# Placement of the output accumulation within the Vector engine's software-pipelined attention step

A Trainium2 kernel in raw Bass, reviewed for correctness before it was run.

## The reference

~~~python
import numpy as np
import jax
import jax.numpy as jnp
def _softmax(x, axis=-1):
    return jax.nn.softmax(x, axis=axis)
def _gelu(x):
    return jax.nn.gelu(x, approximate=True)
def _silu(x):
    return jax.nn.silu(x)
def _sigmoid(x):
    return jax.nn.sigmoid(x)
def _layernorm(x, axis=-1, eps=1e-05):
    m = jnp.mean(x, axis=axis, keepdims=True)
    v = jnp.var(x, axis=axis, keepdims=True)
    return (x - m) / jnp.sqrt(v + eps)
def _scatter_add(tgt, idx, src, axis=0):
    return tgt.at[idx].add(src)
def _segment_sum(src, seg, n):
    return jax.ops.segment_sum(src, seg, n)
kernel_name = 'mk_macaron_d1_jaxref_r8_3621d6'
def setup_inputs(seed: int=0):
    np.random.seed(seed)
    _w = jnp.asarray
    def _L0_attn_setup():
        import jax, jax.numpy as jnp
        import numpy as np
        B, N, DE, H, DH = (2, 128, 128, 16, 64)
        DK = H * DH
        MIN_EXP = -30.0
        EPS = 0.0001
        key = jax.random.key(seed)
        ks = jax.random.split(key, 8)
        def g(i, shape, sc=1.0):
            return jax.random.normal(ks[i], shape, jnp.float32) * sc
        freqs = 10000.0 ** (-np.arange(DH // 2, dtype=np.float64) / (DH // 2))
        omega = jnp.asarray(np.tile(freqs[None, :], (H, 1)), jnp.float32)
        return {'x': g(0, (B, N, DE)), 'Wq': g(1, (DE, 2 * DK), 1.0 / np.sqrt(DE)), 'Wk': g(2, (DE, 2 * DK), 1.0 / np.sqrt(DE)), 'Wv': g(3, (DE, 2 * DK), 1.0 / np.sqrt(DE)), 'Wo': g(4, (2 * DK, DE), 1.0 / np.sqrt(2 * DK)), 'omega': omega, 'mu_raw': g(5, (H,)) - 2.0, 'sigma_raw': g(6, (H,)), 'eta_raw': jnp.ones((H,), jnp.float32), 'gamma_raw': jnp.ones((H,), jnp.float32), 'tau': jnp.ones((H,), jnp.float32), 'nu_raw': jnp.ones((H,), jnp.float32) * 4.0}
    _L0_attn_in = _L0_attn_setup()
    def _L0_ffn_setup():
        import jax, jax.numpy as jnp
        import numpy as np
        B, S, D = (4, 256, 128)
        E, K = (8, 2)
        H = 176
        key = jax.random.key(seed)
        kx, kr, k1, k2, k3 = jax.random.split(key, 5)
        s = 0.02
        return {'x': jax.random.normal(kx, (B, S, D), dtype=jnp.float32), 'w_router': jax.random.normal(kr, (E, D), dtype=jnp.float32) * s, 'w1': jax.random.normal(k1, (E, D, H), dtype=jnp.float32) * s, 'w2': jax.random.normal(k2, (E, H, D), dtype=jnp.float32) * s, 'w3': jax.random.normal(k3, (E, D, H), dtype=jnp.float32) * s}
    _L0_ffn_in = _L0_ffn_setup()
    _d = {'L0_attn_x': _L0_attn_in['x'], 'L0_attn_Wq': _L0_attn_in['Wq'], 'L0_attn_Wk': _L0_attn_in['Wk'], 'L0_attn_Wv': _L0_attn_in['Wv'], 'L0_attn_Wo': _L0_attn_in['Wo'], 'L0_attn_omega': _L0_attn_in['omega'], 'L0_attn_mu_raw': _L0_attn_in['mu_raw'], 'L0_attn_sigma_raw': _L0_attn_in['sigma_raw'], 'L0_attn_eta_raw': _L0_attn_in['eta_raw'], 'L0_attn_gamma_raw': _L0_attn_in['gamma_raw'], 'L0_attn_tau': _L0_attn_in['tau'], 'L0_attn_nu_raw': _L0_attn_in['nu_raw'], 'L0_ffn_w_router': _L0_ffn_in['w_router'], 'L0_ffn_w1': _L0_ffn_in['w1'], 'L0_ffn_w2': _L0_ffn_in['w2'], 'L0_ffn_w3': _L0_ffn_in['w3']}
    _x0 = _d['L0_attn_x']
    _d['L0_attn_x'] = jax.random.normal(jax.random.fold_in(jax.random.key(seed), 1), (8, 512, 128), dtype=_x0.dtype)
    del _x0
    return _d
def reference(L0_attn_x, L0_attn_Wq, L0_attn_Wk, L0_attn_Wv, L0_attn_Wo, L0_attn_omega, L0_attn_mu_raw, L0_attn_sigma_raw, L0_attn_eta_raw, L0_attn_gamma_raw, L0_attn_tau, L0_attn_nu_raw, L0_ffn_w_router, L0_ffn_w1, L0_ffn_w2, L0_ffn_w3):
    def _L0_attn_ref(x, Wq, Wk, Wv, Wo, omega, mu_raw, sigma_raw, eta_raw, gamma_raw, tau, nu_raw):
        import jax, jax.numpy as jnp
        import numpy as np
        B, N, DE, H, DH = (2, 128, 128, 16, 64)
        DK = H * DH
        MIN_EXP = -30.0
        EPS = 0.0001
        B_, N_, _ = x.shape
        H_, d_half = omega.shape
        DH_ = 2 * d_half
        DKt = H_ * DH_
        def cproj(W):
            z = x @ W
            D = W.shape[1] // 2
            zc = jax.lax.complex(z[..., :D], z[..., D:])
            return zc.reshape(B_, N_, H_, DH_)
        q, k, v = (cproj(Wq), cproj(Wk), cproj(Wv))
        om = jnp.concatenate([omega, -omega], axis=-1)
        t = jnp.arange(N_, dtype=jnp.float32)
        ang = t[:, None, None] * om[None]
        phase = jax.lax.complex(jnp.cos(ang), jnp.sin(ang))
        qr = q * phase[None]
        kr = k * phase[None]
        mu = jax.nn.sigmoid(mu_raw) + EPS
        dt = jnp.abs(t[:, None] - t[None, :])
        E = jnp.exp(jnp.clip(-mu[:, None, None] * dt[None], MIN_EXP, 0.0))
        s = jnp.einsum('bihd,bjhd->bhij', qr, jnp.conj(kr)).real
        qn = (q.real ** 2 + q.imag ** 2).sum(-1).transpose(0, 2, 1)
        kn = (k.real ** 2 + k.imag ** 2).sum(-1).transpose(0, 2, 1)
        sigma_sq = jax.nn.softplus(sigma_raw)
        eta_sq = jax.nn.softplus(eta_raw)
        gamma_sq = jax.nn.softplus(gamma_raw)
        V = (sigma_sq / (2.0 * mu))[:, None, None] * (1.0 - E * E) + (eta_sq + gamma_sq)[:, None, None]
        maha = jnp.maximum(qn[..., None] + (E * E)[None] * kn[:, :, None, :] - 2.0 * E[None] * s, 0.0) / V[None]
        nu = jax.nn.softplus(nu_raw)
        coef = (-0.5 * tau * (nu + DH_))[None, :, None, None]
        logits = coef * jnp.log1p(maha / nu[None, :, None, None]) - 0.5 * DH_ * jnp.log(V)[None]
        causal = t[:, None] >= t[None, :]
        logits = jnp.where(causal[None, None], logits, -jnp.inf)
        A = jax.nn.softmax(logits, axis=-1)
        out = jnp.einsum('bhij,bjhd->bihd', A.astype(v.dtype), v)
        y = jnp.concatenate([out.real.reshape(B_, N_, DKt), out.imag.reshape(B_, N_, DKt)], axis=-1)
        return y @ Wo
    def _L0_ffn_ref(x, w_router, w1, w2, w3):
        import jax, jax.numpy as jnp
        import numpy as np
        B, S, D = (4, 256, 128)
        E, K = (8, 2)
        H = 176
        bsz, seqlen, dim = x.shape
        xf = x.reshape(-1, dim)
        scores = jax.nn.softmax(xf @ w_router.T, axis=-1)
        expert_weights, expert_indices = jax.lax.top_k(scores, K)
        h = jax.nn.silu(jnp.einsum('td,edh->eth', xf, w1)) * jnp.einsum('td,edh->eth', xf, w3)
        y = jnp.einsum('eth,ehd->etd', h, w2)
        y_t = jnp.swapaxes(y, 0, 1)
        sel = jnp.take_along_axis(y_t, expert_indices[:, :, None], axis=1)
        out = jnp.sum(expert_weights[:, :, None] * sel, axis=1)
        return out.reshape(bsz, seqlen, dim)
    x = L0_attn_x
    x = x + 0.5 * _L0_ffn_ref(_layernorm(x, axis=-1), L0_ffn_w_router, L0_ffn_w1, L0_ffn_w2, L0_ffn_w3)
    x = x + _L0_attn_ref(_layernorm(x, axis=-1), L0_attn_Wq, L0_attn_Wk, L0_attn_Wv, L0_attn_Wo, L0_attn_omega, L0_attn_mu_raw, L0_attn_sigma_raw, L0_attn_eta_raw, L0_attn_gamma_raw, L0_attn_tau, L0_attn_nu_raw)
    x = x + 0.5 * _L0_ffn_ref(_layernorm(x, axis=-1), L0_ffn_w_router, L0_ffn_w1, L0_ffn_w2, L0_ffn_w3)
    return x
_drawn_inputs = setup_inputs
def setup_inputs(seed=0):
    import zlib
    import numpy as np
    out = dict(_drawn_inputs(seed))
    spreads = {'L0_attn_eta_raw': (1.0, 0.6),
     'L0_attn_gamma_raw': (1.0, 0.6),
     'L0_attn_tau': (1.0, 0.2),
     'L0_attn_nu_raw': (4.0, 0.6)}
    factors = {'L0_ffn_w_router': 8.0, 'L0_ffn_w1': 8.0, 'L0_ffn_w2': 8.0, 'L0_ffn_w3': 8.0}
    for name, (base, spread) in spreads.items():
        noise = np.random.default_rng([zlib.crc32(name.encode()), seed]).standard_normal(out[name].shape)
        drawn = base * np.exp(spread * noise) if base else spread * noise
        out[name] = jnp.asarray(drawn.astype(out[name].dtype))
    for name, factor in factors.items():
        out[name] = (out[name] * factor).astype(out[name].dtype)
    return out
~~~

## The kernel before

This version passed the check below.

Parts that the change does not touch are left out, as marked.

~~~python
from contextlib import ExitStack
from types import SimpleNamespace
import numpy as np
import concourse.bass as bass
from concourse import mybir
F32 = mybir.dt.float32
F32R = mybir.dt.float32r
ALU = mybir.AluOpType
ACT = mybir.ActivationFunctionType
AX = mybir.AxisListType
P = 128
D = 128
B, N = 8, 512
TILES = N // P
TT = B * TILES
H, DH = 16, 64
NE, FH = 8, 176
HC = NE * FH // P
LN_EPS = 1e-5
MU_EPS = 1e-4
MIN_EXP = -30.0
MASKED = -1e18
COEF_MIN = 1e-20
LOWEST = -3.0e38
OFF = {0: 0, 2: 128, 3: 512, 1: 1024}
ORDER = (0, 2, 3, 1)
SW = 1280
(NEG_MU, NEG_A, A_PLUS_B, LAM_SCALE, NEG_LN_NU, INV_COEF, COEF, NEG_NU_A, NU_AB, U_MIN) = range(10)
NPAR = 10
TWO_PI_HI, TWO_PI_MID = 6.28125, 0.0019350051879882812
TWO_PI_LO = float(2 * np.pi - TWO_PI_HI - TWO_PI_MID)
ROUND_MAGIC = 12582912.0
PI_BELOW = 3.1415925
# ... lines 34 to 42 left out
def setup_phase(nc, s):
    with ExitStack() as ctx:
        sb = lambda name, shape, dt=F32: ctx.enter_context(nc.sbuf_tensor(name, shape, dt))
        sem = lambda name: ctx.enter_context(nc.semaphore(name))
# ... lines 47 to 224 left out
def norm_phase(nc, s, tag, route):
    with ExitStack() as ctx:
        sb = lambda name, shape, dt=F32: ctx.enter_context(nc.sbuf_tensor(f"{name}_{tag}", shape, dt))
        sem = lambda name: ctx.enter_context(nc.semaphore(f"{name}_{tag}"))
# ... lines 229 to 354 left out
def ffn_phase(nc, s, tag, last_phase):
    with ExitStack() as ctx:
        sb = lambda name, shape, dt=F32: ctx.enter_context(nc.sbuf_tensor(f"{name}_{tag}", shape, dt))
        sem = lambda name: ctx.enter_context(nc.semaphore(f"{name}_{tag}"))
# ... lines 359 to 375 left out
        SLOTS = 2 * HC
# ... lines 377 to 488 left out
def attention_phase(nc, s):
    PAIRS = H * B
    with ExitStack() as ctx:
        sb = lambda name, shape, dt=F32: ctx.enter_context(nc.sbuf_tensor(name, shape, dt))
        sem = lambda name: ctx.enter_context(nc.semaphore(name))
# ... lines 494 to 522 left out
        S = SimpleNamespace(**{n: sem(n) for n in names.split()})
# ... lines 524 to 556 left out
                    sp.dma_start(sin[par][rows, :], s.trig_d[which, h]).then_inc(trig_in[par], 16)
            load(0, 0)
            with nc.sync.Fori(0, H // 2 - 1) as i:
                load(i, 1)
                load(i, 2)
            load(H // 2 - 1, 1)
        @block.tensor
        def _(pe):
            def a_step(i, k, end):
                n = i * 16 + k
                out, score, proj = stages(k, end)
                if score:
                    m, par, b = n + 1, ((k + 1) // B) % 2, (k + 1) % B
                    head = i * 2 + (k + 1) // B
                    wait(pe, S.rot_done, m + 1)
                    wait(pe, S.es_done, m)
                    wait(pe, S.qn_done, m + 1)
                    r = rot[(k + 1) % 2]
                    for I in ORDER:
                        last = pe.matmul(s.pS[:, OFF[I]:OFF[I] + (I + 1) * P], r[:, I * P:(I + 1) * P],
                                         r[:, N:N + (I + 1) * P], start=True, stop=True)
                    last.then_inc(S.s_done, 1)
                    wait(pe, S.norm_done, m + 1)
                    wo = tuple(w[:, bass.ds(head * P, P)] for w in s.wp)
                    for J in range(TILES):
                        t = slice((b * TILES + J) * P, (b * TILES + J + 1) * P)
                        last = mm3(pe, s.p5[:, J * P:(J + 1) * P], (s.xT[0][:, t], s.xT[1][:, t]), wo, True, True)
                    last.then_inc(S.v_done, 1)
                if k >= -3 and not (end and k + 3 >= 16):
                    q, par, b = n + 3, ((k + 3) // B) % 2, (k + 3) % B
                    head = i * 2 + (k + 3) // B
                    wait(pe, S.w_hi, head + 1)
                    wait(pe, S.w_lo, head + 1)
                    wait(pe, S.swap_done, q)
                    toks = slice(b * N, (b + 1) * N)
                    for j in range(2):
                        last = mm3(pe, s.pQK[:, j * N:(j + 1) * N],
                                   tuple(w[:, j * P:(j + 1) * P] for w in wqk[par]),
                                   (s.xT[0][:, toks], s.xT[1][:, toks]), True, True)
                    last.then_inc(S.qk_done, 1)
                c = n + 2
                if out:
                    def turn(r):
                        wait(pe, S.trc_done, n * 3 + r)
                        for col in range(r * N, min((r + 1) * N, SW), P):
                            last = pe.transpose(s.p6[:, col - r * N:col - r * N + P], z[:, col:col + P], s.ident[:])
                        last.then_inc(S.tr_done, 1)
                    def average(tiles):
                        for I in tiles:
                            for J in range(I + 1):
                                last = pe.matmul(s.p7[:, I * P:(I + 1) * P],
                                                 probT[:, OFF[I] + J * P:OFF[I] + (J + 1) * P],
                                                 val[k % 2][:, J * P:(J + 1) * P], start=(J == 0), stop=(J == I))
                        return last
                    wait(pe, S.exp_done, n + 1)
                    turn(0)
                    turn(1)
                    wait(pe, S.val_done, n + 1)
                    wait(pe, S.acc_done, n)
                    average((0, 2))
                    turn(2)
                if proj:
                    wait(pe, S.sq_done, c + 1)
                    wait(pe, S.es_done, n + 2)
                    for I in range(TILES):
                        last = pe.matmul(s.pS[:, SW + I:SW + I + 1], squares[:, I * P:(I + 1) * P],
                                         s.ones[:, 0:1], start=True, stop=True)
                    last.then_inc(S.q2_done, 1)
                    wait(pe, S.val_done, n + 2)
                    pe.matmul(s.p5[:], s.ones[:], squares[:, N:2 * N], start=True, stop=True).then_inc(S.kn_done, 1)
                if out:
                    wait(pe, S.trc_done, n * 3 + 2)
                    average((3,))
                    wait(pe, S.trc_done, n * 3 + 3)
                    average((1,)).then_inc(S.av_done, 1)
            steps(nc.tensor, a_step)
        @block.scalar
        def _(a):
            def build(i, off):
                h, par = i * 2 + off, off % 2
                a.wait_ge(S.w_in, h * 16 + 16)
                wait(a, S.qk_done, (i * 2 + off - 1) * B)
                a.activation(wqk[par][0][:], wqk_raw[:], ACT.Copy).then_inc(S.w_hi, 1)
                a.wait_ge(S.arg_done, h + 1)
                a.activation(decay[par][:], decay[par][:], ACT.Exp).then_inc(S.decay_done, 1)
                a.wait_ge(S.decay_done, h + 1)
                wait(a, S.ek_done, (i * 2 + off - 1) * B)
                a.activation(decay2[par][:], decay[par][:], ACT.Square).then_inc(S.decay2_done, 1)
                a.wait_ge(S.decay2_done, h + 1)
                a.activation(lam[par][:], decay2[par][:], ACT.Ln, bias=hp[par][:, A_PLUS_B:A_PLUS_B + 1],
                             scale=hp[par][:, NEG_A:NEG_A + 1]).then_inc(S.lnv_done, 1)
            def square(c):
                wait(a, S.swap_done, c + 1)
                wait(a, S.kn_done, c)
                a.activation(squares[:], swapped[:], ACT.Square).then_inc(S.sq_done, 1)
            def a_step(i, k, end):
                n = i * 16 + k
                out, score, proj = stages(k, end)
                if proj:
                    c = n + 2
                    wait(a, S.cos_done, c + 1)
                    wait(a, S.sin_done, c)
                    a.activation(swapped[0:DH, :], s.pQK[DH:P, :], ACT.Copy)
                    a.activation(swapped[DH:P, :], s.pQK[0:DH, :], ACT.Copy).then_inc(S.swap_done, 1)
                if out:
                    a.wait_ge(S.nmax_done, n + 1)
                    for I in ORDER:
                        cols = slice(OFF[I], OFF[I] + (I + 1) * P)
                        last = a.activation(z[:, cols], z[:, cols], ACT.Exp, bias=nmax[:, I:I + 1],
                                            accum_out=rsum[:, k % 2, I:I + 1])
                    last.then_inc(S.exp_done, 1)
                if proj:
                    square(c)
                if out:
                    for r in range(3):
                        a.wait_ge(S.tr_done, n * 3 + r + 1)
                        wait(a, S.av_done, n)
                        w = min(N, SW - r * N)
                        a.activation(probT[:, r * N:r * N + w], s.p6[:, 0:w], ACT.Copy).then_inc(S.trc_done, 1)
                if score:
                    m = n + 1
                    wait(a, S.v_done, m + 1)
                    wait(a, S.av_done, m - 1)
                    a.activation(val[(k + 1) % 2][:], s.p5[:], ACT.Copy).then_inc(S.val_done, 1)
                    wait(a, S.u_done, m + 1)
                    a.activation(u[:], u[:], ACT.Ln).then_inc(S.ln_done, 1)
                if proj:
                    par = ((k + 2) // B) % 2
                    wait(a, S.kn_done, c + 1)
                    wait(a, S.ek_done, c)
                    a.activation(knorm[:], s.p5[:], ACT.Identity,
                                 bias=hp[par][:, NEG_NU_A:NEG_NU_A + 1]).then_inc(S.norm_done, 1)
                if head_built(k, end):
                    build(i, head_built(k, end))
            nc.scalar.preload_act_table_set("natural_log_exp_and_others")
            build(0, 0)
            steps(nc.scalar, a_step)
        @block.gpsimd
        def _(g):
            def build(i, off):
                h, par = i * 2 + off, off % 2
                g.wait_ge(S.lnv_done, h + 1)
                apart(g, S.pool_passed)
                g.tensor_scalar(lam[par][:], lam[par][:], hp[par][:, LAM_SCALE:LAM_SCALE + 1],
                                hp[par][:, NEG_LN_NU:NEG_LN_NU + 1], ALU.mult, ALU.add).then_inc(S.lam0_done, 1)
            def a_step(i, k, end):
                n = i * 16 + k
                proj = stages(k, end)[2]
                if proj:
                    c, par = n + 2, ((k + 2) // B) % 2
                    wait(g, S.swap_done, c + 1)
                    wait(g, trig_in[par], i * 128 + ((k + 2) // (2 * B) + 1) * 128)
                    g.tensor_tensor(two(by_sin[:]), two(swapped[:]), both(sin[par]), ALU.mult).then_inc(S.sin_done, 1)
                    wait(g, S.cos_done, c + 1)
                    wait(g, S.sin_done, c + 1)
                    wait(g, S.s_done, c - 1)
                    g.tensor_tensor(rot[k % 2][:], by_cos[:], by_sin[:], ALU.add).then_inc(S.rot_done, 1)
                    wait(g, S.decay2_done, i * 2 + (k + 2) // B + 1)
                    wait(g, S.norm_done, c + 1)
                    wait(g, S.sum_done, c - 1)
                    for I in ORDER:
                        cols = slice(OFF[I], OFF[I] + (I + 1) * P)
                        last = g.tensor_tensor(ek[k % 2][:, cols], decay2[par][:, cols], knorm[:, 0:(I + 1) * P],
                                               ALU.mult)
                    last.then_inc(S.ek_done, 1)
                if head_built(k, end):
                    build(i, head_built(k, end))
            build(0, 0)
            steps(nc.gpsimd, a_step)
        @block.vector
        def _(v):
            def build_front(i, off):
                h, par = i * 2 + off, off % 2
                wait(v, S.norm_done, (i * 2 + off - 1) * B)
                v.tensor_copy(hp[par][:], s.params[:, bass.ds(h, 1), :].rearrange("p a c -> p (a c)")).then_inc(S.hp_done, 1)
                v.wait_ge(S.hp_done, h + 1)
                v.tensor_scalar(decay[par][:], s.dist[:], hp[par][:, NEG_MU:NEG_MU + 1], MIN_EXP,
                                ALU.mult, ALU.max).then_inc(S.arg_done, 1)
                v.wait_ge(S.w_hi, h + 1)
                wait(v, S.qk_done, (i * 2 + off - 1) * B)
                v.tensor_tensor(wqk[par][1][:], wqk_raw[:], wqk[par][0][:].bitcast(F32),
                                ALU.subtract).then_inc(S.w_lo, 1)
            def build_back(i, off):
                h, par = i * 2 + off, off % 2
                v.wait_ge(S.lam0_done, h + 1)
                for I in range(TILES):
                    cols = slice(OFF[I] + I * P, OFF[I] + (I + 1) * P)
                    last = v.scalar_tensor_tensor(lam[par][:, cols], s.upper[:], hp[par][:, INV_COEF:INV_COEF + 1],
                                                  lam[par][:, cols], ALU.mult, ALU.add)
                last.then_inc(S.lam_done, 1)
            def accumulate(k, n):
                b = k % B
                v.wait_ge(S.av_done, n + 1)
                v.wait_ge(S.rinv_done, n + 1)
                for I in range(TILES):
                    xt = s.x_sb[:, b * TILES + I, :]
                    last = v.scalar_tensor_tensor(xt, s.p7[:, I * P:(I + 1) * P], rinv[:, k % 2, I:I + 1], xt,
                                                  ALU.mult, ALU.add)
                last.then_inc(S.acc_done, 1)
            def a_step(i, k, end):
                if k >= 0:
                    accumulate(k, i * 16 + k)
                k = k + 1
                n = i * 16 + k
                out, score, proj = stages(k, end)
                if proj:
                    c, par = n + 2, ((k + 2) // B) % 2
                    head = i * 2 + (k + 2) // B
                    wait(v, trig_in[par], i * 128 + ((k + 2) // (2 * B) + 1) * 128)
                    wait(v, S.qk_done, c + 1)
                    wait(v, S.rot_done, c)
                    v.tensor_tensor(two(by_cos[:]), two(s.pQK[:]), both(cos[par]), ALU.mult).then_inc(S.cos_done, 1)
                if out:
                    par = (k // B) % 2
                    head = i * 2 + k // B
                    v.wait_ge(S.ln_done, n + 1)
                    v.wait_ge(S.lam_done, head + 1)
                    wait(v, S.exp_done, n)
                    wait(v, S.tr_done, n * 3)
                    apart(v, S.dve_passed)
                    for I in ORDER:
                        cols = slice(OFF[I], OFF[I] + (I + 1) * P)
                        last = v.tensor_tensor_reduce(z[:, cols], u[:, cols], lam[par][:, cols],
                                                      hp[par][:, COEF:COEF + 1], LOWEST, ALU.add, ALU.max,
                                                      zmax[:, I:I + 1])
                    last.then_inc(S.zred_done, 1)
                    v.wait_ge(S.zred_done, n + 1)
                    v.tensor_scalar(nmax[:], zmax[:], -1.0, None, ALU.mult).then_inc(S.nmax_done, 1)
                if score:
                    m, par = n + 1, ((k + 1) // B) % 2
                    wait(v, S.decay_done, i * 2 + (k + 1) // B + 1)
                    wait(v, S.s_done, m + 1)
                    wait(v, S.zred_done, m)
                    v.scalar_tensor_tensor(u[:], s.pS[:, 0:SW], -2.0, decay[par][:], ALU.mult,
                                           ALU.mult).then_inc(S.es_done, 1)
                if score:
                    par = ((k + 1) // B) % 2
                    wait(v, S.ek_done, m + 1)
                    wait(v, S.es_done, m + 1)
                    v.tensor_tensor(u[:], u[:], ek[(k + 1) % 2][:], ALU.add).then_inc(S.sum_done, 1)
                    wait(v, S.sum_done, m + 1)
                    wait(v, S.qn_done, m + 1)
                    for I in ORDER:
                        cols = slice(OFF[I], OFF[I] + (I + 1) * P)
                        last = v.tensor_scalar(u[:, cols], u[:, cols], qnorm[:, (k + 1) % 2, I:I + 1],
                                               hp[par][:, U_MIN:U_MIN + 1], ALU.add, ALU.max)
                    last.then_inc(S.u_done, 1)
                if out:
                    v.wait_ge(S.exp_done, n + 1)
                    v.reciprocal(rinv[:, k % 2, :], rsum[:, k % 2, :]).then_inc(S.rinv_done, 1)
                if proj:
                    par = ((k + 2) // B) % 2
                    wait(v, S.q2_done, c + 1)
                    v.tensor_scalar(qnorm[:, k % 2, :], s.pS[:, SW:SW + TILES], hp[par][:, NU_AB:NU_AB + 1],
                                    None, ALU.add).then_inc(S.qn_done, 1)
                if head_built(k, end):
                    build_front(i, head_built(k, end))
                if head_built(k - 1, end):
                    build_back(i, head_built(k - 1, end))
            build_front(0, 0)
            build_back(0, 0)
            steps(nc.vector, a_step)
            v.wait_ge(S.acc_done, PAIRS)
            for t in range(TT):
                last = v.bn_stats(stats[:, t, :], s.x_sb[:, t, :])
            last.then_inc(S.stat_done, 1)
            v.wait_ge(S.stat_done, 1)
            for t in range(TT):
                v.bn_aggr(s.mv[:, t, :], stats[:, t, :])
def program(nc, args, out):
    with ExitStack() as ctx:
        sb = lambda name, shape, dt=F32: ctx.enter_context(nc.sbuf_tensor(name, shape, dt))
        ps = lambda name, shape: ctx.enter_context(nc.psum_tensor(name, shape, F32))
        s = SimpleNamespace(**args)
        s.out = out
        s.trig_d = nc.dram_tensor("trig_d", [3, H, DH // 2, N], F32, kind="Internal").ap()
        s.x_sb = sb("x_sb", [P, TT, D])
        s.xT = [sb(f"xT_{h}", [P, B * N], F32R) for h in ("hi", "lo")]
        s.mv = sb("mv", [P, TT, 2])
        s.w13 = [sb(f"w13_{h}", [P, 2 * HC * P], F32R) for h in ("hi", "lo")]
        s.w2s = [sb(f"w2_{h}", [P, HC * P], F32R) for h in ("hi", "lo")]
        s.wr = [sb(f"wr_{h}", [P, NE], F32R) for h in ("hi", "lo")]
        s.wp = [sb(f"wp_{h}", [P, H * P], F32R) for h in ("hi", "lo")]
        s.params = sb("params", [P, H, NPAR])
        s.ident = sb("ident", [P, P])
        s.ones = sb("ones", [P, P])
        s.dist = sb("dist", [P, SW])
        s.upper = sb("upper", [P, P])
        s.before = sb("before", [P, NE * NE])
        s.pS = ps("pS", [P, 3 * N])
        s.pQK = ps("pQK", [P, 2 * N])
        s.p5, s.p6, s.p7 = (ps(f"p{k}", [P, N]) for k in (5, 6, 7))
        setup_phase(nc, s)
        for layer in range(2):
            with (nc.sbuf_tensor(f"wT{layer}", [2 * NE, B * N], F32R) as wT,
                  nc.sbuf_tensor(f"selr{layer}", [2 * NE, HC * P], F32R) as selr):
                s.wT, s.selr = wT, selr
                norm_phase(nc, s, f"n{layer}", True)
                ffn_phase(nc, s, f"f{layer}", layer == 1)
            if layer == 0:
                norm_phase(nc, s, "na", False)
                attention_phase(nc, s)
def kernel(**inputs):
    import concourse.bacc as bacc
    from concourse.bass_utils import run_bass_kernel_spmd
    a = {k[3:]: np.asarray(v) for k, v in inputs.items()}
    c = np.ascontiguousarray
    def heads(w):
        return w.reshape(D, 2, H, DH).transpose(2, 0, 1, 3).reshape(H, D, 2 * DH)
    row, col = np.arange(P)[:, None], np.arange(N)[None, :]
    dist = np.zeros((P, SW), np.float32)
    for tile, off in OFF.items():
        w = (tile + 1) * P
        dist[:, off:off + w] = np.abs(tile * P + row - col[:, :w])
    unit = np.arange(NE * FH)[None, :] // FH
    arrays = {
        "x": c(a["attn_x"]),
        "wqk": c(np.concatenate([heads(a["attn_Wq"]), heads(a["attn_Wk"])], axis=2)),
        "wv": c(heads(a["attn_Wv"])),
        "wo": c(a["attn_Wo"].reshape(2, H, DH, D).transpose(1, 0, 2, 3).reshape(H, 2 * DH, D)),
        "omega": c(a["attn_omega"].reshape(4, P).T),
        "head_vec": c(np.stack([a["attn_" + n] for n in (
            "mu_raw", "sigma_raw", "eta_raw", "gamma_raw", "nu_raw", "tau")])),
        "w_router": c(a["ffn_w_router"].T),
        "w1": c(a["ffn_w1"]), "w3": c(a["ffn_w3"]), "w2": c(a["ffn_w2"].reshape(NE * FH, D)),
        "t_row": np.arange(N, dtype=np.float32),
        "ident_d": np.eye(P, dtype=np.float32),
        "dist_d": dist,
        "upper_d": np.where(np.arange(P)[None, :] > row, MASKED, 0.0).astype(np.float32),
        "before_d": (np.arange(NE)[None, :] < np.arange(NE)[:, None]).astype(np.float32).reshape(-1),
        "sel": c((unit == np.arange(2 * NE)[:, None] % NE).astype(np.float32)),
    }
    nc = bacc.Bacc("TRN2", target_bir_lowering=False, num_devices=1)
    args = {n: nc.dram_tensor(f"in_{n}", v.shape, F32, kind="ExternalInput").ap() for n, v in arrays.items()}
    out = nc.dram_tensor("out_x", (B, N, D), F32, kind="ExternalOutput").ap()
    program(nc, args, out)
    r = run_bass_kernel_spmd(nc, [{f"in_{n}": v for n, v in arrays.items()}], core_ids=[0])
    return r.results[0]["out_x"]
~~~

## The change

The Vector engine folds each finished attention pair into the residual with `accumulate`, which reads the averaged values in `s.p7` and scales them by `rinv`. The change moves that work from the head of the step to the tail, after the next pairs' `cos`, `z`, `u` and `qnorm` work. Vector then issues the operations that feed Scalar, GpSimd and Tensor first, and it no longer begins each step by waiting for the previous pair's last average. The pair index and the number of accumulations are unchanged.

~~~diff
--- before.py
+++ after.py
@@ -753,10 +753,8 @@
                     last = v.scalar_tensor_tensor(xt, s.p7[:, I * P:(I + 1) * P], rinv[:, k % 2, I:I + 1], xt,
                                                   ALU.mult, ALU.add)
                 last.then_inc(S.acc_done, 1)
             def a_step(i, k, end):
-                if k >= 0:
-                    accumulate(k, i * 16 + k)
                 k = k + 1
                 n = i * 16 + k
                 out, score, proj = stages(k, end)
                 if proj:
@@ -808,8 +806,10 @@
                     par = ((k + 2) // B) % 2
                     wait(v, S.q2_done, c + 1)
                     v.tensor_scalar(qnorm[:, k % 2, :], s.pS[:, SW:SW + TILES], hp[par][:, NU_AB:NU_AB + 1],
                                     None, ALU.add).then_inc(S.qn_done, 1)
+                if k >= 1:
+                    accumulate(k - 1, n - 1)
                 if head_built(k, end):
                     build_front(i, head_built(k, end))
                 if head_built(k - 1, end):
                     build_back(i, head_built(k - 1, end))
~~~

## The check

The check is the build for the chip, then a run in the instruction-level simulator with its race detector on. The run must end, and the outputs must be finite and agree with the reference within bounds. The ways it can end:

A. it passes
B. a data race: two accesses to the same memory (SBUF, PSUM or DRAM) that nothing orders, a PSUM bank conflict among them
C. a semaphore race: a wait that different increments can meet, or an increment or clear that is not ordered with a wait and can change what the wait sees
D. deadlock or hang: instructions wait on each other for ever, whether the build finds the cycle, the simulator stops, or the run times out
E. NaN or inf turns up in an output or on the way
F. wrong values: finite, but they differ from the reference by more than the check allows
G. a read of memory that was never written or still holds another tile's data, or an access out of bounds
H. the build refuses the kernel: no space, an operand or instruction that the hardware rules do not allow, or a check of the builder such as low-precision accumulation
I. the chip stops the program with an error

## The review, before the run

Only Vector's order inside `a_step` changes, so the question is which engine waits on something that Vector now does later.

**Indices.** The old call was `accumulate(k, i * 16 + k)` before `k = k + 1`. The new call is `accumulate(k - 1, n - 1)` under `k >= 1`, after the increment. It handles the same pairs with the same parity and still gives one `acc_done` increment per pair. The final `v.wait_ge(S.acc_done, PAIRS)` still matches.

**`rinv`.** `rinv[:, k % 2, :]` for pair n is now written before `accumulate(n-1)` reads the other half. The half that pair n writes was last read by `accumulate(n-2)`, one step earlier on the same engine. This is safe, since before the write Vector waits for its own `zred_done` of pair n, which is raised after that read.

**`x_sb`.** Only Vector touches it here. Each pair writes its own `b * TILES + I` tiles, and a tile returns only eight pairs later. This is safe, since in between Vector waits for its own `zred_done` increments, which are raised after the earlier accumulate.

**`s.p7`.** Tensor writes it in `average`, and Vector reads it after `v.wait_ge(S.av_done, n + 1)`. Reuse is guarded by Tensor's `wait(pe, S.acc_done, n)` before `average((0, 2))`. The data is protected, but this guard makes Tensor's step n depend on `accumulate(n-1)`.

**Tensor's step n, in program order:**
- scores and values for m = n+1
- QK for n+3
- `turn(0)`, `turn(1)`
- `wait(pe, S.acc_done, n)`, then `average((0, 2))`, `turn(2)`
- the `proj` block, whose `last.then_inc(S.q2_done, 1)` serves c = n+2
- `average((3,))`, `average((1,))` with `av_done`

So the q2 increment number c+1 = n+3 is issued only after `acc_done` has reached n.

**Vector's step n after the change:** `cos`, `z`/`nmax`, `u`, `rinv`, then `wait(v, S.q2_done, c + 1)` with c = n+2, the `qnorm` write, and only then `accumulate(k - 1, n - 1)`. That last call is what raises `acc_done` to n.

**With numbers.**
- q2 is issued for c=0 at n=-2, c=1 at n=-1, c=2 at n=0 and c=3 at n=1.
- At n=0 Tensor's wait is for `acc_done` >= 0, which holds at once. `q2_done` reaches 3, and Vector's step 0 passes with no accumulate.
- At n=1 Tensor passes `exp_done` >= 2, because Vector's `nmax` for pair 1 comes early in its step. It also passes `val_done` >= 2, then stops at `acc_done` >= 1 with the semaphore at 0.
- Vector in step 1 gets `s_done` 3 from the first part of Tensor's step 1, `ek_done` 3 and `qn_done` 3 from earlier steps, and `exp_done` 2. It then stops at `q2_done` >= 4 with the semaphore at 3.
- The fourth `q2_done` lies behind Tensor's blocked wait. The first `acc_done` lies behind Vector's blocked wait.

**No other way out.** `acc_done` is incremented only in `accumulate`, and `q2_done` only in Tensor's `proj` block. Both engines issue their streams in order, so neither can step past its wait. Scalar and GpSimd soon run out of work behind them. This is the unsatisfiable set of semaphore waits that the Trainium skill's page "Debugging Trainium Hangs" lists as a cause of kernel hangs.

The old order had no cycle. `accumulate(n-1)` needed only `av_done` n from Tensor's step n-1, and it ran before Vector asked for q2 of step n. Placing the accumulate before the `q2_done` wait, for example right after the `rinv` reciprocal, would also avoid the cycle.

**Other failures first.** Shapes, dtypes, allocations and numerics are untouched. The steps before n=1 contain no accumulate in either version, so nothing new can race or go wrong earlier.

The place that deserves the least trust is the pair `wait(v, S.q2_done, c + 1)` ahead of the accumulate and `wait(pe, S.acc_done, n)` ahead of q2.

A 2%, B 1%, C 1%, D 94%, E 0.5%, F 0.5%, G 0.5%, H 0.3%, I 0.2%

Forecast: D

## The result

The version deadlocked.

~~~text
DeadlockException: Deadlock detected!
simulate(): machine quiescent with 22 timeline(s) still parked — deadlock:
  core 0 I-10425: parked on SemWait { wait: SyncWait { sync_type: semaphore, id: 169, ant_name: Some("w_lo"), wait_mode: sem_ge_reg, wait_value: None, wait_reg: Some("SP_tmp_2861") }, receive_overhead_ns: 0 }
  core 0 I-3114: parked on DeviceAcquire { device: Engine { engine: PE, component: WAIT_STAGE }, role: OTHER, parts: DeviceParts { mask: 65535, mode: 0 } }
  core 0 I-3114: parked on SemWait { wait: SyncWait { sync_type: semaphore, id: 202, ant_name: Some("acc_done"), wait_mode: sem_ge_reg, wait_value: None, wait_reg: Some("PE_tmp_2978") }, receive_overhead_ns: 29 }
  core 0 I-3115: parked on DeviceAcquire { device: Engine { engine: PE, component: WAIT_STAGE }, role: OTHER, parts: DeviceParts { mask: 65535, mode: 0 } }
  core 0 I-3116: parked on DeviceAcquire { device: Engine { engine: PE, component: WAIT_STAGE }, role: OTHER, parts: DeviceParts { mask: 65535, mode: 0 } }
  core 0 I-3117: parked on DeviceAcquire { device: Engine { engine: PE, component: WAIT_STAGE }, role: OTHER, parts: DeviceParts { mask: 65535, mode: 0 } }
  core 0 I-3119: parked on DeviceAcquire { device: Engine { engine: PE, component: WAIT_STAGE }, role: OTHER, parts: DeviceParts { mask: 65535, mode: 0 } }
  core 0 I-5301: parked on SemWait { wait: SyncWait { sync_type: semaphore, id: 198, ant_name: Some("tr_done"), wait_mode: sem_ge_reg, wait_value: None, wait_reg: Some("Activation_tmp_5298") }, receive_overhead_ns: 4 }
  core 0 I-6423: parked on SemWait { wait: SyncWait { sync_type: semaphore, id: 183, ant_name: Some("norm_done"), wait_mode: sem_ge_reg, wait_value: None, wait_reg: Some("Pool_tmp_6410") }, receive_overhead_ns: 8 }
  core 0 I-6986: parked on SemWait { wait: SyncWait { sync_type: semaphore, id: 184, ant_name: Some("q2_done"), wait_mode: sem_ge_reg, wait_value: None, wait_reg: Some("DVE_tmp_6942") }, receive_overhead_ns: 7 }
  core 0 I-6988: parked on DeviceAcquire { device: Engine { engine: DVE, component: WAIT_STAGE }, role: OTHER, parts: DeviceParts { mask: 65535, mode: 0 } }
  Core 0: PE waits for DVE, DVE waits for PE.
  The program has branches, so an instruction said to be still to come may never run.
  Core 0: PE is stuck at I-3114 (Matmult, kernel.py:607): acc_done (Sem202) is 0 and must be >= 1. DVE I-6992 (TensorScalarPtr, kernel.py:753) would add 1, but comes 5 instructions after I-6986, where DVE is stuck; 31 more instructions would add to it.
[cut]
~~~

## The repair

A later version passed the same check. Against the failing version:

~~~diff
--- before.py
+++ after.py
@@ -796,25 +796,25 @@
                     wait(v, S.qn_done, m + 1)
                     for I in ORDER:
                         cols = slice(OFF[I], OFF[I] + (I + 1) * P)
                         last = v.tensor_scalar(u[:, cols], u[:, cols], qnorm[:, (k + 1) % 2, I:I + 1],
                                                hp[par][:, U_MIN:U_MIN + 1], ALU.add, ALU.max)
                     last.then_inc(S.u_done, 1)
                 if out:
                     v.wait_ge(S.exp_done, n + 1)
                     v.reciprocal(rinv[:, k % 2, :], rsum[:, k % 2, :]).then_inc(S.rinv_done, 1)
+                if k >= 1:
+                    accumulate(k - 1, n - 1)
                 if proj:
                     par = ((k + 2) // B) % 2
                     wait(v, S.q2_done, c + 1)
                     v.tensor_scalar(qnorm[:, k % 2, :], s.pS[:, SW:SW + TILES], hp[par][:, NU_AB:NU_AB + 1],
                                     None, ALU.add).then_inc(S.qn_done, 1)
-                if k >= 1:
-                    accumulate(k - 1, n - 1)
                 if head_built(k, end):
                     build_front(i, head_built(k, end))
                 if head_built(k - 1, end):
                     build_back(i, head_built(k - 1, end))
             build_front(0, 0)
             build_back(0, 0)
             steps(nc.vector, a_step)
             v.wait_ge(S.acc_done, PAIRS)
             for t in range(TT):
~~~

## Which parts matter

Each of these was run through the same check:

- only the part of the repair at lines 805 to 805 (from `if proj:`) of the failing version: failed with a data race ("PsumBankConflict: PSUM bank conflict (core 0): PE WRITE(p7) and the earlier DVE READ(p7) both use PSUM bank 7, partitions 0-31, and nothing orders them: the earlier instruction is DVE instruction #651 and engine PE is only synchronized with DVE instructions through #647. Two engines may not access one 2048-byte PSUM bank within the same 32-partition quadrant at the same time, reads included and whether or not their bytes overlap (here partitions 0-127 on DVE and 0-127 on PE): the bank is one single-ported RAM per partition and the hardware does not arbit")
- only the part of the repair at lines 810 to 811 (from `if k >= 1:`) of the failing version: deadlocked, as before

## Why

**The fault.** `accumulate(k - 1, n - 1)` was moved below `wait(v, S.q2_done, c + 1)`. On Tensor, the matmuls that raise `q2_done` are issued after `wait(pe, S.acc_done, n)`. Only `accumulate` raises `acc_done`. The two waits therefore close a cycle.

**Code order, step n, with c = n+2.**
- Tensor: `turn(0)`, `turn(1)`, then `wait(pe, S.acc_done, n)`, `average((0, 2))`, `turn(2)`, and then the `proj` block with `last.then_inc(S.q2_done, 1)`.
- Vector: the `z`, `u` and `rinv` work, then `wait(v, S.q2_done, c + 1)`, the `qnorm` write, and then `accumulate(n-1)` with `last.then_inc(S.acc_done, 1)`.

On each engine, the increment the other side needs stands behind that engine's own wait.

**Arithmetic.** `q2_done` rises once per pair c, in step c-2. It stands at 3 after step 0, where Tensor asks only for `acc_done` >= 0. In step 1 Tensor needs `acc_done` >= 1, and the value is 0. Vector in step 1 needs `q2_done` >= 4, and the fourth increment lies behind Tensor's wait. The first accumulate lies behind Vector's wait.

**The message.** The tool says that `acc_done` "is 0 and must be >= 1" at I-3114, a Matmult. It says that the Vector instruction that would add 1 "comes 5 instructions after I-6986, where DVE is stuck". I-6986 is parked on `q2_done`. The required 0-to-1 step matches n = 1, the first step whose wait is positive.

Other parked waits follow from this. An Activation instruction sits on `tr_done`; the code puts `turn(2)` behind Tensor's blocked wait. A Pool instruction sits on `norm_done`, which Scalar, in a step with `out`, raises only after its three `probT` copies.

**The repair.** It puts `accumulate(k - 1, n - 1)` after the `rinv` reciprocal and before the `q2_done` wait, and it deletes the later call. At that place the accumulate needs `av_done` n from the end of Tensor's step n-1, and `rinv_done` n from Vector's own earlier step. The Tensor signal that Vector needs from step n before this point is `s_done`, which Tensor raises ahead of its `acc_done` wait. The cycle is gone, and the semaphores still order the uses of `s.p7` printed above. This is a cure and does not merely silence the check.

**Both parts are needed, as the partial runs show.**
- The deletion alone deadlocked as before. It leaves no call to `accumulate` in `a_step`, so `acc_done` stays at 0.
- The insertion alone got past this deadlock but failed with a data race on `p7`. Two calls per pair give two `acc_done` increments per pair. In step 1 the first call's increment satisfies Tensor's wait, so Tensor may rewrite `s.p7` while the second call still reads it. The message fits: the Vector read is instruction #651, and Tensor is synchronized with Vector only through #647. By the code, the second call would also add to `x_sb` a second time, and where `proj` holds it reads `s.p7` after `average((0, 2))` has rewritten tiles 0 and 2.

**Not settled.** The printed message does not give the value of `q2_done` or the value Vector required. The 3 and 4 come from counting the code. The two instructions #647 and #651 are not tied to particular calls here. The bodies of `steps` and `stages` are left out above, so the first trips are counted from the printed conditions. Whether the move to the later position of the repair saves any time is not shown.

## On a chip

The chip would hang as well: the Trainium skill's page "Debugging Trainium Hangs" names an unsatisfiable set of semaphore waits as a cause of kernel hangs, and by the code neither engine can reach its increment. The execute would then end in the runtime's timeout; this was not run on a chip.

## The review in hindsight

The review was right in letter and in cause. The deciding step was to write out Tensor's step in program order and note that the `q2_done` increment "is issued only after `acc_done` has reached n", then do the same for Vector and find `accumulate` after the `q2_done` wait.

The count "The fourth `q2_done` lies behind Tensor's blocked wait" placed the stop at n = 1. The tool's `acc_done` of 0 against a required 1 agrees with that.

The remedy it suggested, "right after the `rinv` reciprocal", is the place the passing repair uses. It did not mention that a fix must leave exactly one call per pair. The run with two calls shows that this matters, but the review was not examining a repair, so this is no flaw in its reasoning.

## What to carry to other kernels

When an operation that raises a semaphore moves later in an in-order engine's stream, list every wait it now stands behind. For each one, check whether the increment that satisfies it comes, directly or through a chain of engines, after a wait for the semaphore that was moved. Count the first trip whose wait value is above zero, because earlier trips can pass. When moving such an operation, keep the number of increments per trip that the waits count on: here, by the code, two calls per pair released the buffer's writer before the last read, and that run ended in a PSUM conflict.
